# A change to a kernel

A Trainium2 kernel in Tile. Each change is traced through the code before it is run; then its result is given, and at the end why.

## The inputs

The reference program's inputs, by name, type and shape:

~~~text
x: float32 [8, 48, 48, 192]
L0_conv_in_proj_w: float32 [768, 192]
L0_conv_conv_w: float32 [384, 1, 3, 3]
L0_conv_conv_b: float32 [384]
L0_conv_x_proj_w: float32 [4, 44, 384]
L0_conv_dt_w: float32 [4, 384, 12]
L0_conv_dt_bias: float32 [4, 384]
L0_conv_A_logs: float32 [1536, 16]
L0_conv_Ds: float32 [1536]
L0_conv_ln_w: float32 [384]
L0_conv_ln_b: float32 [384]
L0_conv_out_proj_w: float32 [192, 384]
L1_conv_in_proj_w: float32 [4, 768, 192]
L1_conv_conv_w: float32 [4, 384, 1, 3]
L1_conv_conv_b: float32 [4, 384]
L1_conv_x_proj_w: float32 [4, 44, 384]
L1_conv_dt_proj_w: float32 [4, 384, 12]
L1_conv_dt_proj_b: float32 [4, 384]
L1_conv_A_log: float32 [4, 384, 16]
L1_conv_D_skip: float32 [4, 384]
L1_conv_out_proj_w: float32 [4, 192, 384]
~~~

## The kernel

This version passes the check below. Lines that stand in the diff are not repeated here, as marked.

~~~python
from contextlib import ExitStack
import numpy as np
# ... lines 3 to 9 stand in the diff
AF = mybir.ActivationFunctionType
ALU = mybir.AluOpType
PSUM = bass.MemoryType.PSUM
DRAM = bass.MemoryType.DRAM
NIMG = 8
S = 48
L = S * S
C = 192
CP = 96
NM = 2
DI = 384
P = 128
NJ = 3
N = 16
R = 12
E = R + 2 * N
RT = 8
T = RT * S
NC = L // T
# ... lines 29 to 37 stand in the diff
def rows(ap):
    return ap.rearrange("p (a b) -> p a b", b=S)
class Common:
    def __init__(self, ctx, tc):
        self.tc, self.nc = tc, tc.nc
        nc = self.nc
        self.const = ctx.enter_context(tc.tile_pool(name="const", bufs=1))
        self.ps_y = ctx.enter_context(tc.tile_pool(name="ps_y", bufs=1, space=PSUM))
        self.ps_b = ctx.enter_context(tc.tile_pool(name="ps_b", bufs=2, space=PSUM))
# ... lines 47 to 52 stand in the diff
        nc.gpsimd.memset(self.gmat, 1.0 / GROUP)
        g3 = self.gmat.rearrange("p (g c) -> p g c", c=GROUP)
        ng = CP // GROUP
        nc.gpsimd.affine_select(
            out=g3, in_=g3, compare_op=ALU.is_ge, fill=0.0,
            base=0, pattern=[[-GROUP, ng], [0, GROUP]], channel_multiplier=1,
        )
        nc.gpsimd.affine_select(
            out=g3, in_=g3, compare_op=ALU.is_ge, fill=0.0,
# ... lines 62 to 69 stand in the diff
        self.nc.vector.tensor_scalar(a, a, -1.0, None, ALU.mult)
# ... lines 71 to 105 stand in the diff
        bc = self.bcd.tile([2, N, T], F32, tag="bc", name="bc")
        bt = pool.tile([P, 2, TB, E], F32, tag="bt", name="bt", bufs=2)
        for i, item in enumerate(pair):
            wts = item["wts"]
            ps = self.work("xd_ps")
            psv = rows(ps[:E, :T])
            for j in range(NJ):
# ... lines 113 to 118 stand in the diff
            yield
            ps = self.work("bt_ps")
            for b in range(TB):
                nc.tensor.transpose(
                    ps[:, b * E : (b + 1) * E], xd[:, b * P : (b + 1) * P], self.ident[:E, :E]
                )
# ... lines 125 to 147 stand in the diff
            for j in range(NJ):
                nc.tensor.transpose(
                    ps[:, j * P : (j + 1) * P], du[:, j, b * P : (b + 1) * P], self.ident
# ... lines 151 to 174 stand in the diff
            a, views = decay()
            for s in range(NS):
                n, j = divmod(g * NS + s, NJ)
                dst, src = views(a[:, s, :], item["dt"][:, j, :])
                nc.scalar.activation(dst, src, AF.Exp, scale=item["A"][:, j, n : n + 1])
            das[f] = a
        def fetch(f):
            i, g = divmod(f, NG)
            if g % NJ == 0:
                ccs[i, g // NJ] = self.spread(pool, items[i]["bc"], g // NJ * 2)
        def weigh(f):
            i, g = divmod(f, NG)
            item = items[i]
            p, r = divmod(g, NJ)
            todo = [(n, b) for n in (2 * p, 2 * p + 1) if n not in direct for b in range(TB)]
            for n, b in todo[r * len(todo) // NJ : (r + 1) * len(todo) // NJ]:
                if b == 0:
                    bts[i, n] = pool.tile([P, TB, DI], F32, tag="bT", name="bT", bufs=3)
                nc.scalar.activation(
                    bts[i, n][:, b, :], item["dtu"][:, b, :], AF.Copy,
                    scale=item["bt"][:, b, R + n : R + n + 1],
                )
        def place(f):
            i, g = divmod(f, NG)
            item = items[i]
            ps = self.ps_b.tile([P, 1024], F32, tag="b", name="b")
            segs = [divmod(g * NS + s, NJ) for s in range(NS)]
            for s, (n, j) in enumerate(segs):
                for b in range(TB):
                    to = s * T + b * P
                    if n in direct:
                        of = item["bt"][:, b, R + n : R + n + 1].to_broadcast((P, P))
                    else:
                        of = bts[i, n][:, b, j * P : (j + 1) * P]
                    nc.tensor.transpose(ps[:, to : to + P], of, self.ident)
            bps[f] = ps
        def multiply(f):
            i, g = divmod(f, NG)
            ps = bps[f]
            segs = [divmod(g * NS + s, NJ) for s in range(NS)]
            own = [s for s, (n, j) in enumerate(segs) if n in direct]
            if own:
                lo, hi = own[0], own[-1] + 1
                b = ps[:, lo * T : hi * T]
                j = segs[lo][1]
                du = items[i]["du"][:, j : j + hi - lo, :].rearrange("p j t -> p (j t)")
                nc.vector.tensor_tensor(b, b, du, ALU.mult)
        def gather(f):
            i, g = divmod(f, NG)
            cc = ccs[i, g // NJ]
            h = hs[f]
            k = g % NJ
            c = cc if k == 1 else cc[:, k // 2, :].unsqueeze(1).to_broadcast((P, NS, T))
            nc.gpsimd.tensor_tensor(h, h, c, ALU.mult)
        def add(f):
# ... lines 230 to 249 stand in the diff
                    nc.tensor.transpose(
                        ps[:, b * P : (b + 1) * P], yt[:, b, j * P : (j + 1) * P], self.ident
# ... lines 252 to 265 stand in the diff
            fetch(f)
            weigh(f)
        decays(0)
        decays(1)
# ... lines 270 to 282 stand in the diff
                fetch(f + LEAD)
# ... lines 284 to 316 stand in the diff
        nc.scalar.dma_start(t, w[name])
        return t
    win, cw, cb, xp, dtw, dtb = [load(n) for n in ("in", "conv_w", "conv_b", "xp", "dtw", "dtb")]
    A, D, lnw, lnb, wout = [load(n) for n in ("A", "D", "ln_w", "ln_b", "out")]
    cm.negative_exp(A)
    diag = wp.tile([P, NJ * 9, P], F32, name="l0_diag")
    cm.diagonals(diag, cw.rearrange("p j k -> p (j k)"))
    dsum = wp.tile([P, NJ], F32, name="l0_dsum")
    nc.vector.tensor_tensor(dsum, D[:, 0, :], D[:, 1, :], ALU.add)
    nc.vector.tensor_tensor(dsum, dsum, D[:, 2, :], ALU.add)
# ... lines 327 to 458 stand in the diff
        v = v[:, 2 * stage : 2 * stage + 2]
        t = wp.tile(list(v.shape), F32, name=f"s{stage}_{name}")
        nc.scalar.dma_start(t, v)
        return t
    cb, xp, dtw, dtb = [load(n) for n in ("conv_b", "xp", "dtw", "dtb")]
    A, D, wout = [load(n) for n in ("A", "D", "out")]
# ... lines 465 to 477 stand in the diff
        nc.scalar.dma_start(winz[:, d], v[:, :, DI:])
        for k in range(K):
            for m in range(NM):
                nc.vector.tensor_tensor(taps[:, d, k, m, :], wx[:, d, m, :], cw[:, d, k, :], ALU.mult)
    das = [wp.tile([P, NS, T], F32, name=f"s{stage}_da{i}") for i in range(4)]
# ... lines 483 to 591 stand in the diff
        return np.moveaxis(v, -1, 0)
    def model(v):
        v = v.reshape(*v.shape[:-2], NM, CP, v.shape[-1])
        return np.moveaxis(v, -2, 0)
    t = {}
    t["x"] = a["x"].reshape(NIMG, L, NM, CP).transpose(0, 3, 2, 1)
    g = lambda n: a["L0_conv_" + n]
    t["w0_in"] = model(g("in_proj_w").T)
    t["w0_conv_w"] = np.moveaxis(inner(g("conv_w").reshape(DI, 9).T), 1, 2)
    t["w0_conv_b"] = inner(g("conv_b"))
    t["w0_xp"] = np.moveaxis(inner(g("x_proj_w")), 2, 3)
    t["w0_dtw"] = g("dt_w").transpose(2, 0, 1)
    t["w0_dtb"] = inner(g("dt_bias"))
    t["w0_A"] = np.moveaxis(inner(g("A_logs").reshape(4, DI, N).transpose(0, 2, 1)), 2, 3)
    t["w0_D"] = inner(g("Ds").reshape(4, DI))
    t["w0_ln_w"] = inner(g("ln_w"))
    t["w0_ln_b"] = inner(g("ln_b"))
    t["w0_out"] = np.moveaxis(inner(g("out_proj_w")), 1, 2)
    g = lambda n: a["L1_conv_" + n]
    t["w1_in"] = model(g("in_proj_w").transpose(0, 2, 1))
    t["w1_conv_w"] = g("conv_w").reshape(4, DI, 3).transpose(0, 2, 1)[None]
    t["w1_conv_b"] = inner(g("conv_b"))
    t["w1_xp"] = np.moveaxis(inner(g("x_proj_w")), 2, 3)
    t["w1_dtw"] = g("dt_proj_w").transpose(2, 0, 1)
    t["w1_dtb"] = inner(g("dt_proj_b"))
    t["w1_A"] = np.moveaxis(inner(g("A_log").transpose(0, 2, 1)), 2, 3)
    t["w1_D"] = inner(g("D_skip"))
    t["w1_out"] = np.moveaxis(inner(g("out_proj_w")), 2, 3)
    return {k: np.ascontiguousarray(v) for k, v in t.items()}
def kernel(**inputs):
    import concourse.bacc as _bacc
    from concourse.bass_utils import run_bass_kernel_spmd as _run
    t = laid_out({k: np.asarray(v) for k, v in inputs.items()})
    nc = _bacc.Bacc("TRN2", target_bir_lowering=False, num_devices=1)
    aps = {
        k: nc.dram_tensor(f"in_{k}", v.shape, mybir.dt.from_np(v.dtype), kind="ExternalInput").ap()
        for k, v in t.items()
    }
    out = nc.dram_tensor("out_0", (NIMG, CP, NM, L), F32, kind="ExternalOutput").ap()
    w0 = {k[3:]: v for k, v in aps.items() if k.startswith("w0_")}
    w1 = {k[3:]: v for k, v in aps.items() if k.startswith("w1_")}
    with tile.TileContext(nc) as tc:
        whole(tc, aps["x"], out, w0, w1)
    r = _run(nc, [{f"in_{k}": v for k, v in t.items()}], core_ids=[0])
    y = r.results[0]["out_0"]
    return y.transpose(0, 3, 2, 1).reshape(NIMG, S, S, C)
~~~

## The check

Each version is built for the chip and then run in the instruction-level simulator with its race detector on. The run must end, and the outputs must be finite and agree with the reference within bounds. A version can fail by a data race, a semaphore race, a deadlock, NaN or inf, wrong values, a read of memory that it has not written, or a refusal by the build. The simulator fills memory that was never written with NaN and refuses most reads of bytes that still belong to an earlier tile. Tile gives a tile its slot at its first write; tiles of one tag take their slots in the order in which the code first writes them, while other ready work may be reordered; a deadlock over slots is found when the kernel is built.

## Change 1, to the kernel above

~~~diff
--- before.py
+++ after.py
@@ -3,7 +3,6 @@
 import concourse.bass as bass
 import concourse.tile as tile
 from concourse import mybir
-from concourse.bass import ds
 from concourse.masks import make_identity
 from concourse._compat import with_exitstack
 F32 = mybir.dt.float32
@@ -29,9 +28,10 @@
 TB = T // P
 NS = 2
 NG = N * NJ // NS
-DIRECT = ((3, 9, 13), (1, 3, 5, 9, 11, 13))
+MID = 10
 LEAD = 4
 GROUP = 6
+DIRECT = ((3, 9, 13), (1, 3, 5, 9, 11, 13))
 def mirrored(ap):
     (pstep, pnum), (step, num) = ap.ap
     return bass.AP(ap.tensor, ap.offset + (num - 1) * step, [(pstep, pnum), (-step, num)])
@@ -47,6 +47,8 @@
         self.ps_w = ctx.enter_context(tc.tile_pool(name="ps_w", bufs=1, space=PSUM))
         self.dram = ctx.enter_context(tc.tile_pool(name="dram", bufs=1, space=DRAM))
         self.bcd = ctx.enter_context(tc.tile_pool(name="bcd", bufs=3, space=DRAM))
+        self.scanning = False
+        self.later = []
         self.ident = self.const.tile([P, P], F32, name="ident")
         make_identity(nc, self.ident)
         self.gmat = self.const.tile([CP, CP], F32, name="gmat")
@@ -62,8 +64,8 @@
             base=GROUP - 1, pattern=[[GROUP, ng], [0, GROUP]], channel_multiplier=-1,
         )
     def work(self, name):
-        return self.ps_w.tile([P, 512], F32, tag="wk", name=name)
-    def free(self, name):
+        if self.scanning:
+            return self.ps_w.tile([P, 512], F32, tag="wk", name=name)
         return self.ps_b.tile([P, 1024], F32, tag="b", name=name)
     def negative_exp(self, a):
         self.nc.scalar.activation(a, a, AF.Exp)
@@ -71,35 +73,25 @@
     def diagonals(self, out, w):
         for i in range(w.shape[1]):
             self.nc.vector.tensor_scalar(out[:, i, :], self.ident, w[:, i : i + 1], None, ALU.mult)
-    def group_stats(self, pool, halves, eps):
+    def group_norm(self, pool, st, scale, shift, eps):
         nc = self.nc
-        st = pool.tile([CP, NM, NC, 6], F32, tag="gn_st", name="gn_st")
-        mv = pool.tile([CP, NM, 2], F32, tag="gn_mv", name="gn_mv")
+        mv = pool.tile([CP, NM, 2], F32, tag="gn_mv", name="gn_mv", bufs=2)
         for m in range(NM):
-            for c in range(NC):
-                nc.vector.bn_stats(st[:, m, c, :], halves[m][:, c * T : (c + 1) * T])
             nc.vector.bn_aggr(mv[:, m, :], st[:, m].rearrange("p c s -> p (c s)"))
-        mean = pool.tile([CP, NM], F32, tag="gn_mean", name="gn_mean")
+        mean = pool.tile([CP, NM], F32, tag="gn_mean", name="gn_mean", bufs=2)
         ps = self.work("gn_ps")
         nc.tensor.matmul(ps[:CP, :NM], self.gmat, mv[:, :, 0], start=True, stop=True)
         nc.vector.tensor_copy(mean, ps[:CP, :NM])
-        d = pool.tile([CP, NM], F32, tag="gn_d", name="gn_d")
+        yield
+        d = pool.tile([CP, NM], F32, tag="gn_d", name="gn_d", bufs=2)
         nc.vector.tensor_tensor(d, mv[:, :, 0], mean, ALU.subtract)
         nc.vector.tensor_tensor(d, d, d, ALU.mult)
         nc.vector.tensor_tensor(d, d, mv[:, :, 1], ALU.add)
-        ps2 = self.work("gn_ps2")
-        nc.tensor.matmul(ps2[:CP, :NM], self.gmat, d, start=True, stop=True)
-        rstd = pool.tile([CP, NM], F32, tag="gn_rstd", name="gn_rstd")
-        nc.vector.tensor_scalar(rstd, ps2[:CP, :NM], eps, None, ALU.add)
-        nc.scalar.activation(rstd, rstd, AF.Sqrt)
-        nc.vector.reciprocal(rstd, rstd)
-        return mean, rstd
-    def in_proj(self, ps, w, j, rhs):
-        to = rows(ps[:, :T])
-        for m in range(NM):
-            self.nc.tensor.matmul(
-                to, w[:, m, j * P : (j + 1) * P], rhs(m), start=(m == 0), stop=(m == NM - 1)
-            )
+        ps = self.work("gn_ps2")
+        nc.tensor.matmul(ps[:CP, :NM], self.gmat, d, start=True, stop=True)
+        nc.vector.tensor_scalar(scale, ps[:CP, :NM], eps, -0.5, ALU.add, ALU.pow)
+        nc.vector.scalar_tensor_tensor(shift, mean, -1.0, scale, ALU.mult, ALU.mult)
+        yield
     def project(self, pool, pair):
         nc = self.nc
         dt = pool.tile([P, 2, NJ, T], F32, tag="dt", name="dt", bufs=2)
@@ -113,6 +105,8 @@
                 nc.tensor.matmul(
                     psv, wts["xp"][:, j, :], item["u"](j), start=(j == 0), stop=(j == NJ - 1)
                 )
+                if j + 1 < NJ:
+                    yield True
             xd = pool.tile([E, T], F32, tag="xd", name="xd", bufs=1)
             nc.scalar.copy(xd, ps[:E, :T])
             nc.sync.dma_start(bc[i], xd[R + N : E, :])
@@ -125,23 +119,26 @@
             nc.scalar.copy(bt[:, i].rearrange("p b e -> p (b e)"), ps[:, : TB * E])
             yield
             for j in range(NJ):
-                pd = self.work("dt_ps")
+                ps = self.work("dt_ps")
                 nc.tensor.matmul(
-                    pd[:, :T], wts["dtw"][:, j * P : (j + 1) * P], xd[:R, :], start=True, stop=True
+                    ps[:, :T], wts["dtw"][:, j * P : (j + 1) * P], xd[:R, :], start=True, stop=True
                 )
                 nc.vector.tensor_scalar(
-                    dt[:, i, j, :], pd[:, :T], wts["dtb"][:, j : j + 1], None, ALU.add
+                    dt[:, i, j, :], ps[:, :T], wts["dtb"][:, j : j + 1], None, ALU.add
                 )
                 yield
             item.update(dt=dt[:, i], bt=bt[:, i], bc=bc[i])
         nc.scalar.activation(dt, dt, AF.Softplus)
         yield
+    def product(self, pool, item):
+        nc = self.nc
+        item["du"] = du = pool.tile([P, NJ, T], F32, tag="du", name="du", bufs=2)
+        for j in range(NJ):
+            nc.gpsimd.tensor_tensor(
+                rows(du[:, j, :]), rows(item["dt"][:, j, :]), item["u"](j), ALU.mult
+            )
     def turned(self, pool, item):
-        nc = self.nc
-        du = pool.tile([P, NJ, T], F32, tag="du", name="du", bufs=2)
-        for j in range(NJ):
-            nc.gpsimd.tensor_tensor(rows(du[:, j, :]), rows(item["dt"][:, j, :]), item["u"](j), ALU.mult)
-        yield
+        nc, du = self.nc, item["du"]
         dtu = pool.tile([P, TB, DI], F32, tag="dtu", name="dtu", bufs=2)
         for b in range(TB):
             ps = self.work("du_ps")
@@ -151,24 +148,30 @@
                 )
             nc.scalar.copy(dtu[:, b, :], ps[:, :DI])
             yield
-        item.update(du=du, dtu=dtu)
+        item["dtu"] = dtu
     def spread(self, pool, bc, n):
-        t = pool.tile([P, 2, T], F32, tag="cc", name="cc", bufs=4)
+        t = pool.tile([P, 2, T], F32, tag="cc", name="cc", bufs=3)
         row = bc[n : n + 2, :]
         src = bass.AP(row.tensor, row.offset, [(0, P), (1, 2 * T)])
         self.nc.sync.dma_start(t.rearrange("p n t -> p (n t)"), src)
         return t
-    def stream(self, pool, items, direct, begin, decay, scan, finish):
+    def stream(self, pool, items, direct, begin, decay, scan, finish, slots, pace):
         nc = self.nc
         total = len(items) * NG
         das, bts, ccs, bps, hs = {}, {}, {}, {}, {}
-        work = []
-        def advance():
-            if work:
+        work, later = [], self.later
+        state = dict(credit=0.0, held=None)
+        def advance(queue):
+            while queue:
+                if state["held"] is None and queue is work:
+                    queue.sort(key=lambda w: w[0])
                 try:
-                    next(work[0])
+                    state["held"] = queue if next(queue[0][1]) else None
+                    return True
                 except StopIteration:
-                    work.pop(0)
+                    state["held"] = None
+                    queue.pop(0)
+            return False
         def decays(f):
             i, g = divmod(f, NG)
             item = items[i]
@@ -230,20 +233,19 @@
             i, g = divmod(f, NG)
             item = items[i]
             if g == 0:
-                item["y"] = self.ps_y.tile([P, NJ, 512], F32, tag="y", name="y")
+                item["sum"] = self.ps_y.tile([P, NJ, 512], F32, tag="y", name="y")
             h = hs.pop(f)
             for s in range(NS):
                 n, j = divmod(g * NS + s, NJ)
                 for b in range(TB):
                     nc.tensor.matmul(
-                        item["y"][:, b, j * P : (j + 1) * P], h[:, s, b * P : (b + 1) * P],
+                        item["sum"][:, b, j * P : (j + 1) * P], h[:, s, b * P : (b + 1) * P],
                         self.ident, is_transpose=True, skip_group_check=True,
                         start=(n == 0 and j == 0), stop=(n == N - 1 and j == NJ - 1),
                     )
-        def back(item):
+        def leave(item):
             yt = pool.tile([P, TB, DI], F32, tag="yt", name="yt", bufs=1)
-            nc.scalar.copy(yt, item["y"][:, :, :DI])
-            yield
+            nc.scalar.copy(yt, item["sum"][:, :, :DI])
             def y(j):
                 ps = self.work("yb_ps")
                 for b in range(TB):
@@ -252,14 +254,23 @@
                     )
                 return ps
             item["y"] = y
-            yield from finish(item)
+            return finish(item)
         def prepare(p):
             yield from begin(p)
             yield from self.project(pool, items[2 * p : 2 * p + 2])
-        guard = self.tc.manual_schedule(engines=None)
-        guard.__enter__()
+        def slot():
+            state["credit"] = min(state["credit"] + pace, 2.0)
+            queue = state["held"]
+            if queue is None:
+                queue = later if state["credit"] >= 1.0 and later else work
+            if queue is later:
+                state["credit"] -= 1.0
+            if not advance(queue):
+                advance(later if queue is work else work)
+        self.scanning = True
         for _ in prepare(0):
             pass
+        self.product(pool, items[0])
         for _ in self.turned(pool, items[0]):
             pass
         for f in range(LEAD):
@@ -270,13 +281,12 @@
         place(0)
         for f in range(total + 2):
             i, g = divmod(f, NG)
-            if g == 0 and i + 1 < len(items):
-                if i % 2 == 0:
-                    work.append(self.turned(pool, items[i + 1]))
-                    if i + 2 < len(items):
-                        work.append(prepare(i // 2 + 1))
-                else:
-                    work.append(self.turned(pool, items[i + 1]))
+            if g == 0 and i % 2 == 0 and i + 2 < len(items):
+                work.append((f + NG + MID - 1, prepare(i // 2 + 1)))
+            if g == MID and i + 1 < len(items):
+                self.product(pool, items[i + 1])
+            if g == MID + 1 and i + 1 < len(items):
+                work.append((f + NG - MID - LEAD - 1, self.turned(pool, items[i + 1])))
             if f + 2 < total:
                 decays(f + 2)
             if f + LEAD < total:
@@ -284,33 +294,31 @@
                 weigh(f + LEAD)
             if f + 1 < total:
                 place(f + 1)
+            for _ in range(2, slots):
+                slot()
             if f < total:
-                h = pool.tile([P, NS, T], F32, tag="h", name="h", bufs=5)
+                h = pool.tile([P, NS, T], F32, tag="h", name="h", bufs=4)
                 hs[f] = h
                 multiply(f)
                 scan(items[i], g, h, das.pop(f), bps.pop(f))
             if 1 <= f <= total:
                 gather(f - 1)
-            if g < 2 and i > 0 or g > 4:
+            slot()
+            if g < 2 and i > 0 or g > 3:
                 add(f - 2)
-            elif g == 4:
-                for e in (f - 4, f - 3, f - 2):
-                    add(e)
+            elif g == 3:
+                add(f - 3)
+                add(f - 2)
             if g == 1 and i > 0:
-                work.insert(0, back(items[i - 1]))
-            advance()
-            if g % 4 == 3:
-                advance()
-        while work:
-            advance()
-        guard.__exit__(None, None, None)
-def image(ap, b):
-    return ap[b]
+                work.append((f + NG // 2, leave(items[i - 1])))
+            slot()
+        while advance(work) or advance(later):
+            pass
+        self.scanning = False
 @with_exitstack
-def layer0(ctx, cm, x, x2, w):
+def layer0(ctx, cm, x, x2, w, norm):
     tc, nc = cm.tc, cm.nc
     wp = ctx.enter_context(tc.tile_pool(name="l0_w", bufs=1))
-    big = ctx.enter_context(tc.tile_pool(name="l0_big", bufs=1))
     pool = ctx.enter_context(tc.tile_pool(name="l0_p", bufs=2))
     def load(name):
         t = wp.tile(list(w[name].shape), F32, name=f"l0_{name}")
@@ -327,132 +335,211 @@
     nc.vector.tensor_tensor(dsum, dsum, D[:, 3, :], ALU.add)
     ones = wp.tile([P, P], F32, name="l0_ones")
     nc.gpsimd.memset(ones, 1.0 / DI)
-    for b in range(NIMG):
-        xn = big.tile([CP, NM, L], F32, name="xn")
-        nc.sync.dma_start(xn, image(x, b))
-        mean, rstd = cm.group_stats(pool, [xn[:, m, :] for m in range(NM)], 1e-5)
+    pad = wp.tile([P, S + 2, S + 2], F32, name="pad")
+    nc.gpsimd.memset(pad, 0.0)
+    u = wp.tile([P, NJ, L], F32, name="u")
+    acc = wp.tile([P, NJ, L], F32, name="acc")
+    carry = wp.tile([P, N * NJ], F32, name="carry")
+    vs = [cm.dram.tile([P, NJ, L], F32, name=f"v{b}") for b in range(NIMG)]
+    def piece(b, c):
+        xc = pool.tile([CP, NM, T], F32, tag="xc", name="xc", bufs=4)
+        nc.sync.dma_start(xc, x[b][:, :, c * T : (c + 1) * T])
+        return xc
+    def normed(xc, gn, out=None):
+        out = xc if out is None else out
         for m in range(NM):
-            nc.vector.tensor_scalar(
-                xn[:, m, :], xn[:, m, :], mean[:, m : m + 1], rstd[:, m : m + 1],
-                ALU.subtract, ALU.mult,
+            nc.scalar.activation(
+                out[:, m, :], xc[:, m, :], AF.Identity,
+                scale=gn[:, 0, m : m + 1], bias=gn[:, 1, m : m + 1],
             )
-        u = big.tile([P, NJ, L], F32, name="u")
+    gns, done = {}, set()
+    def prologue(b):
+        gn = gns[b] = pool.tile([CP, 2, NM], F32, tag="gn", name="gn", bufs=3)
+        st = pool.tile([CP, NM, NC, 6], F32, tag="gn_st", name="gn_st", bufs=2)
+        for c in range(NC):
+            xc = piece(b, c)
+            yield
+            for m in range(NM):
+                nc.vector.bn_stats(st[:, m, c, :], xc[:, m, :])
+            yield
+        yield from cm.group_norm(pool, st, gn[:, 0], gn[:, 1], 1e-5)
         for j in range(NJ):
-            pad = pool.tile([P, S + 2, S + 2], F32, tag="dt", name="pad", bufs=2)
-            nc.gpsimd.memset(pad, 0.0)
+            nxt = piece(b, 0)
             for c in range(NC):
-                ps = cm.free("xi_ps")
-                cm.in_proj(ps, win, j, lambda m: rows(xn[:, m, c * T : (c + 1) * T]))
+                xc, nxt = nxt, piece(b, c + 1) if c + 1 < NC else None
+                normed(xc, gn)
+                yield
+                ps = cm.work("xi_ps")
+                for m in range(NM):
+                    nc.tensor.matmul(
+                        ps[:, :T], win[:, m, j * P : (j + 1) * P], xc[:, m, :],
+                        start=(m == 0), stop=(m == NM - 1),
+                    )
                 nc.vector.tensor_copy(
-                    pad[:, 1 + c * RT : 1 + (c + 1) * RT, 1 : S + 1],
-                    ps[:, :T].rearrange("p (r q) -> p r q", q=S),
-                )
+                    pad[:, 1 + c * RT : 1 + (c + 1) * RT, 1 : S + 1], rows(ps[:, :T])
+                )
+                yield
             for c in range(NC):
-                ps = cm.free("cv_ps")
+                ps = cm.work("cv_ps")
                 for k in range(9):
                     ky, kx = divmod(k, 3)
                     nc.tensor.matmul(
-                        ps[:, :T].rearrange("p (r q) -> p r q", q=S),
-                        diag[:, j * 9 + k, :],
+                        rows(ps[:, :T]), diag[:, j * 9 + k, :],
                         pad[:, c * RT + ky : (c + 1) * RT + ky, kx : kx + S],
                         start=(k == 0), stop=(k == 8),
                     )
-                nc.scalar.activation(
-                    u[:, j, c * T : (c + 1) * T], ps[:, :T], AF.Silu, bias=cb[:, j : j + 1]
-                )
-        acc = big.tile([P, NJ, L], F32, name="acc")
-        carry = pool.tile([P, N * NJ], F32, tag="carry", name="carry", bufs=1)
-        def seen(t, j, k, c):
-            order = "p (h w) -> p h w" if k % 2 == 0 else "p (h w) -> p w h"
-            return t[:, j, :].rearrange(order, w=S)[:, c * RT : (c + 1) * RT, :]
-        items = []
+                    if k < 8:
+                        yield True
+                v = pool.tile([P, T], F32, tag="v", name="v", bufs=2)
+                nc.scalar.activation(v, ps[:, :T], AF.Identity, bias=cb[:, j : j + 1])
+                nc.sync.dma_start(vs[b][:, j, c * T : (c + 1) * T], v)
+                yield
+        done.add(b)
+    def enter(b):
+        assert b in done
+        nc.sync.dma_start(u, vs[b])
+        if cm.scanning:
+            for _ in range(16):
+                yield
+        nc.scalar.activation(u, u, AF.Silu)
+        yield
+    def tail(b, c):
+        cs = slice(c * T, (c + 1) * T)
+        a = acc[:, :, cs]
+        gn = gns[b]
+        xr = piece(b, c)
+        ps = cm.work("mu_ps")
+        for j in range(NJ):
+            nc.tensor.matmul(ps[:, :T], ones, a[:, j, :], start=(j == 0), stop=(j == NJ - 1))
+            if j + 1 < NJ:
+                yield True
+        nc.vector.tensor_tensor(
+            a, a, ps[:, :T].unsqueeze(1).to_broadcast((P, NJ, T)), ALU.subtract
+        )
+        yield
+        sq = pool.tile([P, NJ, T], F32, tag="z", name="sq", bufs=1)
+        nc.scalar.activation(sq, a, AF.Square)
+        xc = pool.tile([CP, NM, T], F32, tag="xc", name="xn", bufs=4)
+        normed(xr, gn, xc)
+        yield
+        ps = cm.work("var_ps")
+        for j in range(NJ):
+            nc.tensor.matmul(ps[:, :T], ones, sq[:, j, :], start=(j == 0), stop=(j == NJ - 1))
+            if j + 1 < NJ:
+                yield True
+        nc.vector.tensor_scalar(ps[:, :T], ps[:, :T], 1e-6, -0.5, ALU.add, ALU.pow)
+        nc.vector.tensor_tensor(a, a, ps[:, :T].unsqueeze(1).to_broadcast((P, NJ, T)), ALU.mult)
+        yield
+        z = pool.tile([P, NJ, T], F32, tag="z", name="z", bufs=1)
+        for j in range(NJ):
+            ps = cm.work("z_ps")
+            for m in range(NM):
+                nc.tensor.matmul(
+                    ps[:, :T], win[:, m, DI + j * P : DI + (j + 1) * P], xc[:, m, :],
+                    start=(m == 0), stop=(m == NM - 1),
+                )
+                if m == 0:
+                    yield True
+            nc.scalar.copy(z[:, j, :], ps[:, :T])
+            nc.scalar.activation(
+                a[:, j, :], a[:, j, :], AF.Identity,
+                bias=lnb[:, j : j + 1], scale=lnw[:, j : j + 1],
+            )
+            yield
+        nc.scalar.activation(z, z, AF.Silu)
+        for j in range(NJ):
+            nc.gpsimd.tensor_tensor(a[:, j, :], a[:, j, :], z[:, j, :], ALU.mult)
+        yield
+        yield
+        if c == 0:
+            gns[b, 1] = pool.tile([CP, NM, NC, 6], F32, tag="x2_st", name="x2_st", bufs=2)
+        st = gns[b, 1]
+        for m in range(NM):
+            ps = cm.work("o_ps")
+            for j in range(NJ):
+                nc.tensor.matmul(
+                    ps[:CP, :T], wout[:, j, m * CP : (m + 1) * CP], a[:, j, :],
+                    start=(j == 0), stop=(j == NJ - 1),
+                )
+                if j + 1 < NJ:
+                    yield True
+            nc.vector.tensor_tensor(xr[:, m, :], xr[:, m, :], ps[:CP, :T], ALU.add)
+            nc.vector.bn_stats(st[:, m, c, :], xr[:, m, :])
+            yield
+        nc.sync.dma_start(x2[b][:, :, cs], xr)
+        if c == NC - 1:
+            yield from cm.group_norm(pool, st, norm[:, b, 0], norm[:, b, 1], 1e-5)
+        done.add((b, c))
+    def seen(t, j, k, c):
+        order = "p (h w) -> p h w" if k % 2 == 0 else "p (h w) -> p w h"
+        return t[:, j, :].rearrange(order, w=S)[:, c * RT : (c + 1) * RT, :]
+    items = []
+    for b in range(NIMG):
         for k in range(4):
             rev = k >= 2
             order = range(NC - 1, -1, -1) if rev else range(NC)
             for n, c in enumerate(order):
-                items.append(dict(k=k, c=c, reverse=rev, start=(n == 0), A=A[:, k]))
-        def begin(p):
-            for item in items[2 * p : 2 * p + 2]:
-                k, c = item["k"], item["c"]
-                item["wts"] = dict(xp=xp[:, k], dtw=dtw[:, k, :], dtb=dtb[:, k, :])
-                item["u"] = lambda j, k=k, c=c: seen(u, j, k, c)
-            yield from ()
-        def decay():
-            return pool.tile([P, NS, T], F32, tag="a", name="a", bufs=4), lambda a, dt: (a, dt)
-        def scan(item, g, h, a, b):
-            order = mirrored if item["reverse"] else (lambda v: v)
-            if item["start"] and g == 0:
-                nc.gpsimd.memset(carry, 0.0)
-            for s in range(NS):
-                at = g * NS + s
-                nc.vector.tensor_tensor_scan(
-                    order(h[:, s, :]), order(a[:, s, :]), order(b[:, s * T : (s + 1) * T]),
-                    carry[:, at : at + 1], ALU.mult, ALU.add,
-                )
+                items.append(dict(
+                    b=b, k=k, c=c, reverse=rev, start=(n == 0), last=(n == NC - 1), A=A[:, k],
+                    wts=dict(xp=xp[:, k], dtw=dtw[:, k, :], dtb=dtb[:, k, :]),
+                    u=lambda j, k=k, c=c: seen(u, j, k, c),
+                ))
+    per = 4 * NC
+    def begin(p):
+        if 2 * p % per == 0:
+            yield from enter(2 * p // per)
+    def decay():
+        return pool.tile([P, NS, T], F32, tag="a", name="a", bufs=4), lambda a, dt: (a, dt)
+    def scan(item, g, h, a, b):
+        order = mirrored if item["reverse"] else (lambda v: v)
+        if item["start"] and g == 0:
+            nc.gpsimd.memset(carry, 0.0)
+        for s in range(NS):
+            at = g * NS + s
+            nc.vector.tensor_tensor_scan(
+                order(h[:, s, :]), order(a[:, s, :]), order(b[:, s * T : (s + 1) * T]),
+                carry[:, at : at + 1], ALU.mult, ALU.add,
+            )
+        if not item["last"]:
             nc.gpsimd.tensor_copy(
                 carry[:, g * NS : (g + 1) * NS], h[:, :, 0 if item["reverse"] else T - 1]
             )
-        def finish(item):
-            k, c, y = item["k"], item["c"], item["y"]
-            for j in range(NJ):
-                yj = rows(y(j)[:, :T])
-                a = seen(acc, j, k, c)
-                if k == 0:
-                    nc.vector.scalar_tensor_tensor(
-                        a, seen(u, j, k, c), dsum[:, j : j + 1], yj, ALU.mult, ALU.add
-                    )
-                else:
-                    nc.vector.tensor_tensor(a, a, yj, ALU.add)
-                yield
-        cm.stream(pool, items, DIRECT[0], begin, decay, scan, finish)
-        rs = pool.tile([P, L], F32, tag="dt", name="rs", bufs=2)
+    def finish(item):
+        b, k, c, y = item["b"], item["k"], item["c"], item["y"]
+        for j in range(NJ):
+            yj = rows(y(j)[:, :T])
+            a = seen(acc, j, k, c)
+            if k == 0:
+                nc.vector.scalar_tensor_tensor(
+                    a, seen(u, j, k, c), dsum[:, j : j + 1], yj, ALU.mult, ALU.add
+                )
+            else:
+                nc.vector.tensor_tensor(a, a, yj, ALU.add)
+            yield
+    tails = {}
+    def closing(item):
+        b, k, c = item["b"], item["k"], item["c"]
+        if k == 0 and b > 0:
+            while (b - 1, c) not in done:
+                yield next(tails[b - 1], None)
+        yield from finish(item)
+        if k == 3 and item["last"]:
+            tails[b] = meanwhile(b)
+            cm.later.append((0, tails[b]))
+    def meanwhile(b):
         for c in range(NC):
-            a = acc[:, :, c * T : (c + 1) * T]
-            pm = cm.free("mu_ps")
-            for j in range(NJ):
-                nc.tensor.matmul(pm[:, :T], ones, a[:, j, :], start=(j == 0), stop=(j == NJ - 1))
-            nc.vector.tensor_tensor(
-                a, a, pm[:, :T].unsqueeze(1).to_broadcast((P, NJ, T)), ALU.subtract
-            )
-            sq = pool.tile([P, NJ, T], F32, tag="yt", name="sq", bufs=1)
-            nc.scalar.activation(sq, a, AF.Square)
-            pv = cm.free("var_ps")
-            for j in range(NJ):
-                nc.tensor.matmul(pv[:, :T], ones, sq[:, j, :], start=(j == 0), stop=(j == NJ - 1))
-            nc.vector.tensor_scalar(rs[:, c * T : (c + 1) * T], pv[:, :T], 1e-6, None, ALU.add)
-        nc.scalar.activation(rs, rs, AF.Sqrt)
-        nc.vector.reciprocal(rs, rs)
-        for c in range(NC):
-            cs = slice(c * T, (c + 1) * T)
-            a = acc[:, :, cs]
-            xr = pool.tile([CP, NM, T], F32, tag="cc", name="xr", bufs=4)
-            nc.sync.dma_start(xr, image(x, b)[:, :, cs])
-            z = pool.tile([P, NJ, T], F32, tag="du", name="z", bufs=2)
-            for j in range(NJ):
-                ps = cm.free("z_ps")
-                cm.in_proj(ps, win, NJ + j, lambda m: rows(xn[:, m, cs]))
-                nc.scalar.activation(z[:, j, :], ps[:, :T], AF.Silu)
-            nc.vector.tensor_tensor(a, a, rs[:, cs].unsqueeze(1).to_broadcast((P, NJ, T)), ALU.mult)
-            for j in range(NJ):
-                nc.scalar.activation(
-                    a[:, j, :], a[:, j, :], AF.Identity,
-                    bias=lnb[:, j : j + 1], scale=lnw[:, j : j + 1],
-                )
-            nc.vector.tensor_tensor(a, a, z, ALU.mult)
-            for m in range(NM):
-                ps = cm.free("o_ps")
-                for j in range(NJ):
-                    nc.tensor.matmul(
-                        ps[:CP, :T], wout[:, j, m * CP : (m + 1) * CP], a[:, j, :],
-                        start=(j == 0), stop=(j == NJ - 1),
-                    )
-                nc.vector.tensor_tensor(xr[:, m, :], xr[:, m, :], ps[:CP, :T], ALU.add)
-            nc.sync.dma_start(image(x2, b)[:, :, cs], xr)
+            yield from tail(b, c)
+        if b + 2 < NIMG:
+            yield from prologue(b + 2)
+    for _ in prologue(0):
+        pass
+    if NIMG > 1:
+        cm.later.append((0, prologue(1)))
+    cm.stream(pool, items, DIRECT[0], begin, decay, scan, closing, 2, 0.4)
 @with_exitstack
-def layer1_stage(ctx, cm, stage, src, x2, dst, w):
+def layer1_stage(ctx, cm, stage, src, x2, dst, w, norm):
     tc, nc = cm.tc, cm.nc
     wp = ctx.enter_context(tc.tile_pool(name=f"s{stage}_w", bufs=1))
-    big = ctx.enter_context(tc.tile_pool(name=f"s{stage}_big", bufs=1))
     pool = ctx.enter_context(tc.tile_pool(name=f"s{stage}_p", bufs=2))
     def load(name):
         v = w[name]
@@ -465,13 +552,13 @@
     cm.negative_exp(A)
     K = 3
     taps = wp.tile([CP, 2, K, NM, DI], F32, name=f"s{stage}_taps")
+    winz = wp.tile([CP, 2, NM, DI], F32, name=f"s{stage}_winz")
     cw = pool.tile([CP, 2, K, DI], F32, tag="uz", name="cw", bufs=2)
     v = w["conv_w"][:, 2 * stage : 2 * stage + 2]
     nc.scalar.dma_start(
         cw.rearrange("p d k e -> p (d k e)"), bass.AP(v.tensor, v.offset, [(0, CP), (1, 2 * K * DI)])
     )
     wx = pool.tile([CP, 2, NM, DI], F32, tag="uz", name="wx", bufs=2)
-    winz = wp.tile([CP, 2, NM, DI], F32, name=f"s{stage}_winz")
     for d in range(2):
         v = w["in"][:, 2 * stage + d]
         nc.scalar.dma_start(wx[:, d], v[:, :, :DI])
@@ -483,109 +570,128 @@
     for da in das:
         nc.gpsimd.memset(da.rearrange("p n (s t) -> p (n s) t", t=S)[:, :, 0], 0.0)
     PAD = K - 1
-    xn = big.tile([CP, NM, S, S + 2 * PAD], F32, name="xn")
-    nc.gpsimd.memset(xn, 0.0)
-    for b in range(NIMG):
-        raw = big.tile([CP, NM, L], F32, name="raw")
-        nc.sync.dma_start(raw, image(src, b))
-        if stage == 0:
-            mean, rstd = cm.group_stats(pool, [raw[:, m, :] for m in range(NM)], 1e-5)
+    xns = [wp.tile([CP, NM, RT, S + 2 * PAD], F32, name=f"s{stage}_xn{i}") for i in range(2)]
+    for xn in xns:
+        nc.gpsimd.memset(xn, 0.0)
+    def lines(xn, m, d, k):
+        r = xn[:, m]
+        if d == 0:
+            return r[:, :, PAD - k : PAD - k + S]
+        v = r[:, :, PAD + k : PAD + k + S]
+        part, seqs, (step, num) = v.ap
+        return bass.AP(v.tensor, v.offset + (num - 1) * step, [part, seqs, (-step, num)])
+    raws = {}
+    def fetch(b):
+        raws[b] = wp.tile([CP, NM, L], F32, tag="raw", name="raw")
+        nc.sync.dma_start(raws[b], src[b])
+    def begin(p):
+        b, c = divmod(p, NC)
+        xn = xns[p % 2]
         for m in range(NM):
             to = xn[:, m, :, PAD : PAD + S]
-            of = raw[:, m, :].rearrange("p (b a) -> p a b", a=S)
+            of = raws[b][:, m, :].rearrange("p (b a) -> p a b", a=S)[:, c * RT : (c + 1) * RT, :]
             if stage == 0:
                 nc.vector.tensor_scalar(
-                    to, of, mean[:, m : m + 1], rstd[:, m : m + 1], ALU.subtract, ALU.mult
+                    to, of, norm[:, b, 0, m : m + 1], norm[:, b, 1, m : m + 1], ALU.mult, ALU.add
                 )
             else:
                 nc.vector.tensor_copy(to, of)
-        def lines(m, c, d, k):
-            r = xn[:, m, c * RT : (c + 1) * RT, :]
-            if d == 0:
-                return r[:, :, PAD - k : PAD - k + S]
-            v = r[:, :, PAD + k : PAD + k + S]
-            part, seqs, (step, num) = v.ap
-            return bass.AP(v.tensor, v.offset + (num - 1) * step, [part, seqs, (-step, num)])
-        def begin(c):
-            uz = pool.tile([P, 2, 2 * NJ, T], F32, tag="uz", name="uz", bufs=2)
-            for d in range(2):
+        if c == NC - 1 and b + 1 < NIMG:
+            fetch(b + 1)
+        yield
+        uz = pool.tile([P, 2, 2 * NJ, T], F32, tag="uz", name="uz", bufs=2)
+        for d in range(2):
+            for j in range(NJ):
+                ps = cm.work("xc_ps")
+                for k in range(K):
+                    for m in range(NM):
+                        nc.tensor.matmul(
+                            rows(ps[:, :T]), taps[:, d, k, m, j * P : (j + 1) * P],
+                            lines(xn, m, d, K - 1 - k),
+                            start=(k == 0 and m == 0), stop=(k == K - 1 and m == NM - 1),
+                        )
+                        if k < K - 1 or m < NM - 1:
+                            yield True
+                nc.scalar.activation(uz[:, d, j, :], ps[:, :T], AF.Identity, bias=cb[:, d, j : j + 1])
+                yield
+            for j in range(NJ):
+                ps = cm.work("z_ps")
+                for m in range(NM):
+                    nc.tensor.matmul(
+                        rows(ps[:, :T]), winz[:, d, m, j * P : (j + 1) * P], lines(xn, m, d, 0),
+                        start=(m == 0), stop=(m == NM - 1),
+                    )
+                    if m == 0:
+                        yield True
+                nc.scalar.copy(uz[:, d, NJ + j, :], ps[:, :T])
+                yield
+        nc.scalar.activation(uz, uz, AF.Silu)
+        for d in range(2):
+            items[2 * p + d].update(
+                u=lambda j, d=d: rows(uz[:, d, j, :]), own=uz[:, d, :NJ, :], z=uz[:, d, NJ:, :]
+            )
+        yield
+    turn = [0]
+    def decay():
+        da = das[turn[0] % len(das)]
+        turn[0] += 1
+        return da, lambda a, dt: (rows(a)[:, :, 1:], rows(dt)[:, :, 1:])
+    def scan(item, g, h, a, b):
+        flat = "p n t -> p (n t)"
+        nc.vector.tensor_tensor_scan(
+            h.rearrange(flat), a.rearrange(flat), b[:, : NS * T], 0.0, ALU.mult, ALU.add
+        )
+    def finish(item):
+        b, d, c, y, u, z = (item[n] for n in ("b", "d", "c", "y", "own", "z"))
+        cs = slice(c * T, (c + 1) * T)
+        for j in range(NJ):
+            nc.vector.scalar_tensor_tensor(
+                u[:, j, :], u[:, j, :], D[:, d, j : j + 1], y(j)[:, :T], ALU.mult, ALU.add
+            )
+            nc.gpsimd.tensor_tensor(z[:, j, :], z[:, j, :], u[:, j, :], ALU.mult)
+            yield
+        if d == 0:
+            return
+        gated = (item["other"]["z"], z)
+        o = pool.tile([CP, NM, T], F32, tag="o", name="o", bufs=1)
+        if stage == 1:
+            nc.sync.dma_start(o, x2[b][:, :, cs])
+        for m in range(NM):
+            ps = cm.work("o_ps")
+            for e in range(2):
                 for j in range(NJ):
-                    ps = cm.work("xc_ps")
-                    for k in range(K):
-                        for m in range(NM):
-                            nc.tensor.matmul(
-                                rows(ps[:, :T]), taps[:, d, k, m, j * P : (j + 1) * P],
-                                lines(m, c, d, K - 1 - k),
-                                start=(k == 0 and m == 0), stop=(k == K - 1 and m == NM - 1),
-                            )
-                    nc.scalar.activation(uz[:, d, j, :], ps[:, :T], AF.Identity, bias=cb[:, d, j : j + 1])
-                    yield
-                for j in range(NJ):
-                    ps = cm.work("z_ps")
-                    cm.in_proj(ps, winz[:, d], j, lambda m: lines(m, c, d, 0))
-                    nc.scalar.copy(uz[:, d, NJ + j, :], ps[:, :T])
-                    yield
-            nc.scalar.activation(uz, uz, AF.Silu)
-            for d in range(2):
-                item = items[2 * c + d]
-                item["wts"] = dict(xp=xp[:, d], dtw=dtw[:, d, :], dtb=dtb[:, d, :])
-                item["z"] = uz[:, d, NJ:, :]
-                item["gate"] = uz[:, d, :NJ, :]
-                item["u"] = lambda j, d=d: rows(uz[:, d, j, :])
-            yield
-        turn = [0]
-        def decay():
-            da = das[turn[0] % len(das)]
-            turn[0] += 1
-            return da, lambda a, dt: (rows(a)[:, :, 1:], rows(dt)[:, :, 1:])
-        def scan(item, g, h, a, b):
-            flat = "p n t -> p (n t)"
-            nc.vector.tensor_tensor_scan(
-                h.rearrange(flat), a.rearrange(flat), b[:, : NS * T], 0.0, ALU.mult, ALU.add
-            )
-        def finish(item):
-            d, c, y, u, z = (item[n] for n in ("d", "c", "y", "gate", "z"))
-            cs = slice(c * T, (c + 1) * T)
-            for j in range(NJ):
-                nc.vector.scalar_tensor_tensor(
-                    u[:, j, :], u[:, j, :], D[:, d, j : j + 1], y(j)[:, :T], ALU.mult, ALU.add
-                )
-                nc.gpsimd.tensor_tensor(z[:, j, :], z[:, j, :], u[:, j, :], ALU.mult)
-                yield
-            if d == 0:
-                return
-            gated = (item["other"]["z"], z)
-            o = pool.tile([CP, NM, T], F32, tag="o", name="o", bufs=1)
-            if stage == 1:
-                nc.sync.dma_start(o, image(x2, b)[:, :, cs])
-            for m in range(NM):
-                ps = cm.work("o_ps")
-                for e in range(2):
-                    for j in range(NJ):
-                        nc.tensor.matmul(
-                            ps[:CP, :T], wout[:, e, j, m * CP : (m + 1) * CP], gated[e][:, j, :],
-                            start=(e == 0 and j == 0), stop=(e == 1 and j == NJ - 1),
-                        )
-                if stage == 0:
-                    nc.scalar.copy(o[:, m, :], ps[:CP, :T])
-                else:
-                    nc.vector.tensor_tensor(o[:, m, :], o[:, m, :], ps[:CP, :T], ALU.add)
-                yield
-            nc.sync.dma_start(image(dst, b)[:, :, cs], o)
-        items = []
+                    nc.tensor.matmul(
+                        ps[:CP, :T], wout[:, e, j, m * CP : (m + 1) * CP], gated[e][:, j, :],
+                        start=(e == 0 and j == 0), stop=(e == 1 and j == NJ - 1),
+                    )
+                    if e == 0 or j < NJ - 1:
+                        yield True
+            if stage == 0:
+                nc.scalar.copy(o[:, m, :], ps[:CP, :T])
+            else:
+                nc.vector.tensor_tensor(o[:, m, :], o[:, m, :], ps[:CP, :T], ALU.add)
+            yield
+        nc.sync.dma_start(dst[b][:, :, cs], o)
+    items = []
+    for b in range(NIMG):
         for c in range(NC):
             for d in range(2):
-                items.append(dict(d=d, c=c, reverse=False, A=A[:, d]))
+                items.append(dict(
+                    b=b, d=d, c=c, A=A[:, d], wts=dict(xp=xp[:, d], dtw=dtw[:, d, :], dtb=dtb[:, d, :])
+                ))
             items[-1]["other"] = items[-2]
-        cm.stream(pool, items, DIRECT[1], begin, decay, scan, finish)
+    fetch(0)
+    cm.stream(pool, items, DIRECT[1], begin, decay, scan, finish, 3, 0.0)
 @with_exitstack
 def whole(ctx, tc, x, out, w0, w1):
     cm = Common(ctx, tc)
-    x2 = cm.dram.tile([NIMG, CP, NM, L], F32, name="x2")
-    xw = cm.dram.tile([NIMG, CP, NM, L], F32, name="xw")
-    layer0(cm, x, x2, w0)
-    layer1_stage(cm, 0, x2, None, xw, w1)
-    layer1_stage(cm, 1, xw, x2, out, w1)
+    x2 = [cm.dram.tile([CP, NM, L], F32, name=f"x2_{b}") for b in range(NIMG)]
+    xw = [cm.dram.tile([CP, NM, L], F32, name=f"xw_{b}") for b in range(NIMG)]
+    norm = cm.const.tile([CP, NIMG, 2, NM], F32, name="norm")
+    with tc.manual_schedule(engines=None):
+        layer0(cm, [x[b] for b in range(NIMG)], x2, w0, norm)
+        layer1_stage(cm, 0, x2, None, xw, w1, norm)
+        layer1_stage(cm, 1, xw, x2, [out[b] for b in range(NIMG)], w1, norm)
 def laid_out(a):
     def inner(v):
         v = v.reshape(*v.shape[:-1], NJ, P)
~~~

### Trace

1. Hunks in order.
- Imports and constants: `ds` goes, `MID = 10` arrives.
- `Common`: `scanning` and `later` added. `work` now picks tag `wk` (1 bank) while scanning, else tag `b` (2 banks).
- `group_norm`: a generator writing scale and shift, using `ALU.pow`.
- `project`: gains `yield True`. `product` is split out of `turned`. `cc` goes from 4 to 3 bufs, `h` from 5 to 4.
- `stream`: deadline-sorted `work`, a `later` queue with credit, and `leave`, which copies `sum` to `yt` at once.
- `layer0`: one stream over 8 images, with a single `u`, `acc`, `carry`, `pad`; DRAM `v{b}`; `prologue`, `enter`, `tail`, `closing`.
- `layer1_stage`: one stream over images, with two `xn` tiles and one `raw`.
- `whole`: per-image DRAM tiles, `norm`, one manual schedule.

2. PSUM. `ps_y` takes 3 banks, `ps_b` 2 × 2, `ps_w` 1, which makes 8. Could two generators each hold the only `wk` tile? A `yield True` sets `state["held"]`, and `slot` takes `queue = state["held"]` first. `closing` passes on the True that it gets from `next(tails[b - 1], None)`. That closes it unless such a `next` ends one tail chunk and opens the next.

3. SBUF in layer 0, bytes per partition, rounded to 32.
- Const: 512 + 384 + 128 = 1024.
- Weights and fixed tiles: win 6144, cw 128, cb 32, xp 2112, dtw 6144, dtb 64, A 768, D 64, lnw and lnb 64, wout 2304, diag 13824, dsum 32, ones 512, pad 10016, u and acc 55296, carry 192. Sum 97696.
- Pool: xc 12288, gn 96, statistics 1152, mv/mean/d 192, v 3072, z 4608, a 12288, h 12288, dt 18432, bt 2112, xd 1536, du 9216, dtu 9216, yt 4608, cc 9216, bT 13824. Sum 114144.
- Total 212864. The Trainium skill's SBUF page gives about 208 KiB usable, or 212992. It fits by 128 bytes.

4. Slots of `h`, 4 bufs. At g = 3, h(f) is written while h(f-3), h(f-2), h(f-1) live: four tiles. Then `add(f - 3)` and `add(f - 2)` release two. In `cc`, `fetch(f + 4)` with f+4 = 3m comes before `gather(f - 1)`, index 3m-5, group m-2. Groups m-2, m-1, m make three, so both counts are exact and hold.

5. `ps_y`, one slot. `add` of the old item's last h runs at g = 1, then `leave` copies `sum`; the next `sum` is first written at g = 3. `yt` has one slot, so an item's `finish` must end within 24 trips. In layer 0 that is 48 slots. The heaviest case is `closing` at k = 0 with `tail`: 3 (mean), 1, 3 (variance), 6 (z), 2, 6 (output) = 21 yields, plus 3 for `finish`, 3 for `turned` and 7 or 8 for half of a `project`. About 35 fit in 48, since tail work done by `later` counts too.

6. Is `assert b in done` met? `prologue`: 12 + 2 + 3 × (12 + 54) = 212 yields. Pace 0.4 over 22 items of 48 slots gives about 422. A chain `tails[b]` needs 6 × 21 + 2 + 212 = 340. Met, and the queue is empty near the end of each image.

7. `carry`: the last item skips the copy and `start` resets it to zero. `acc`: `while (b - 1, c) not in done` orders the tail's reads ahead of the next image's first write to that chunk. For `gn`, images b and b+1 are live and b+2 is made after tail b has ended; 3 bufs serve.

8. `u` is now one tile for all images. Who reads it last for image b-1, and when does `enter(b)` overwrite it? `enter` issues `nc.sync.dma_start(u, vs[b])` at its first `next`. It sits in `begin(p)` when `2 * p % per == 0`, per = 24. For b = 1, p = 12.
   `prepare(12)` is appended at `g == 0 and i % 2 == 0` with i//2+1 = 12: i = 22, f = 528, deadline 528 + 33.
   The readers for items 22 and 23: projection ran during item 20. `product(items[22])` ran at i = 21, g = 10. `product(items[23])` runs at `g == MID` of i = 22, f = 538. It reads `item["u"](j)`, which is `seen(u, j, 3, 0)`.

9. Does anything hold `prepare(12)` back until f = 538? The deadline only sorts; it is no start time. At f = 528 the earlier entries of `work` are `leave` from item 21, g = 1 (3 yields) and `turned` from g = 12 of that count or so (3 yields), both spent in the 20-odd slots since. Correction: `turned` is appended at `MID + 1`, g = 11; 26 slots remain, with the same result. `later` held only `prologue(1)`, 212 yields, and is empty after about item 6. So the first slot at f = 528 calls `next` on `prepare(12)`, and the DMA into `u` is traced ten trips before the read.
   Even for b ≥ 2 with `later` nonempty, a held convolution run is 9 slots and drives the credit negative, so `work` gets its turn within the 20 slots.

10. Consequence. Tile orders by trace order: `product(items[23])` waits for the DMA and reads image 1's `v` instead of image 0's `u`. In `enter`, `for _ in range(16): yield` then delays `nc.scalar.activation(u, u, AF.Silu)`. After 16 slots (8 trips) Silu may already be traced by f = 538; either way the values belong to image 1. They are finite and written, and the read waits for the DMA, so neither a race nor NaN arises. `du` of item 23 (k = 3, c = 0) is wrong, hence `dtu`, h and y for 384 of 2304 positions of direction 3. It repeats for images 1 to 6 at items 47, 71 and so on; image 7 is spared. `dt`, B and C of item 23 stay right, having been projected earlier. The error enters `acc`, the LayerNorm, x2, the group statistics and both layer 1 stages.

11. Other reads of `u`: `finish` at k = 0 runs early in the image and is safe. The first item of image b has `product` at i = 24b-1, g = 10, after `prepare`: 17 + 15 yields plus 9 for other entries, against 68 slots with `later` empty.

12. Layer 1. `own` and `z` come from `uz`, 2 bufs, a new tile per pair. `xns[p % 2]` alternates, and halo columns stay zero as only `PAD : PAD + S` is written. `raws[b]` is refetched after the last chunk's copies are traced. `ALU.pow` writes fp32 to PSUM from VectorE with one PSUM input, which the skill's PSUM page allows.

13. Weighing. Space, slots and banks hold by exact counts. The one fault is the early overwrite of `u`, certain on the traced order, silent for the build and the race detector. Its visibility depends on how much direction 3's scan weighs against the bound, which the printed lines do not give; a whole chunk driven by another image's input should exceed it. The forecast is finite wrong values.

Verdict before the run: it gives wrong values (chance of passing: 17 in 100).

### Result

The version was refused by the build.

~~~text
ValueError: Not enough space for pool "l0_p" with 111.46875 kb per partition, max_allocated=0 in MemoryType.SB. There was 111.4375 kb per partition left
  Pool allocated at kernel.py:322
  line 740, in kernel: whole(tc, aps["x"], out, w0, w1)
~~~

## Trying a fix

Pool `l0_p` asks 111.46875 kb, step 3's 114144 bytes; 111.4375 kb, or 114112, is left: 32 short. Step 3 counted 98720 outside it, so its 128 spare bytes hid a difference of 160. The change's `bufs=2` on `gn_mv`, `gn_mean` and `gn_d` buys nothing: the `group_norm` calls never overlap. One buffer each frees 96 bytes.

Two hidden faults are mended too. Step 9's DMA must wait for `product` of the previous image's last item. In `layer1_stage`, `prepare` starts at g = 0 and writes a third `uz` in its seventh slot, at g = 2, before `finish` of the pair two back reads that buffer; `finish` also needs the `wk` bank which that write must free. Starting at g = 2 lets the earlier deadline of `leave` win.

~~~diff
--- before.py
+++ after.py
@@ -76,13 +76,13 @@
     def group_norm(self, pool, st, scale, shift, eps):
         nc = self.nc
-        mv = pool.tile([CP, NM, 2], F32, tag="gn_mv", name="gn_mv", bufs=2)
+        mv = pool.tile([CP, NM, 2], F32, tag="gn_mv", name="gn_mv", bufs=1)
         for m in range(NM):
             nc.vector.bn_aggr(mv[:, m, :], st[:, m].rearrange("p c s -> p (c s)"))
-        mean = pool.tile([CP, NM], F32, tag="gn_mean", name="gn_mean", bufs=2)
+        mean = pool.tile([CP, NM], F32, tag="gn_mean", name="gn_mean", bufs=1)
         ps = self.work("gn_ps")
         nc.tensor.matmul(ps[:CP, :NM], self.gmat, mv[:, :, 0], start=True, stop=True)
         nc.vector.tensor_copy(mean, ps[:CP, :NM])
         yield
-        d = pool.tile([CP, NM], F32, tag="gn_d", name="gn_d", bufs=2)
+        d = pool.tile([CP, NM], F32, tag="gn_d", name="gn_d", bufs=1)
         nc.vector.tensor_tensor(d, mv[:, :, 0], mean, ALU.subtract)
         nc.vector.tensor_tensor(d, d, d, ALU.mult)
@@ -282,6 +282,6 @@
         for f in range(total + 2):
             i, g = divmod(f, NG)
-            if g == 0 and i % 2 == 0 and i + 2 < len(items):
-                work.append((f + NG + MID - 1, prepare(i // 2 + 1)))
+            if g == 2 and i % 2 == 0 and i + 2 < len(items):
+                work.append((f + NG + MID - 3, prepare(i // 2 + 1)))
             if g == MID and i + 1 < len(items):
                 self.product(pool, items[i + 1])
@@ -398,4 +398,6 @@
     def enter(b):
         assert b in done
+        while b > 0 and "du" not in items[b * per - 1]:
+            yield
         nc.sync.dma_start(u, vs[b])
         if cm.scanning:
~~~

The pool falls to 114048 bytes, 64 below the space left. Layer 1 counts about 193000 bytes. The waiting `enter` resumes at f = 538 and needs about 38 of the 48 slots before `product` of the next image's first item, with `later` empty by then. Layer 1's `prepare` keeps about 96 slots for about 86 yields. The remaining risk is a slot order or build rule in the much rewritten kernel that no run has reached. Chance of passing: 70 in 100.

The patched version was refused by the build.

~~~text
DOES NOT COMPILE: (TensorScalarPtr: I-215)Source Kernel "kernel:"File "kernel.py",line 92 [INTERNAL_ERROR] [NCC_IXCG864] ISA check failed
 6# 0x000055A5AE7E259B in bin/walrus_driver
[cut]
~~~

### A second try, on top of the first

The first try's fault is gone: pools and slots were accepted, and the refusal now comes from the back end's code generation, which the space error hid. The message, cut at its end, names a `TensorScalarPtr` at line 92. Counting down the diff, with the first patch keeping every line number there, line 92 is `nc.vector.tensor_scalar(scale, ps[:CP, :NM], eps, -0.5, ALU.add, ALU.pow)` in `group_norm`. The old version's add from the same PSUM slice with the same `eps` passed, as did two-operation `tensor_scalar` lines; the likely offender is `ALU.pow`, which the change introduced. `tail` holds the only other use, after `var_ps`. A repair must supply the inverse square root without it: the add, `AF.Sqrt` and `reciprocal`, which the old version used. GpSimd cannot take over, as the operand is in PSUM.

~~~diff
--- before.py
+++ after.py
@@ -90,5 +90,7 @@
         ps = self.work("gn_ps2")
         nc.tensor.matmul(ps[:CP, :NM], self.gmat, d, start=True, stop=True)
-        nc.vector.tensor_scalar(scale, ps[:CP, :NM], eps, -0.5, ALU.add, ALU.pow)
+        nc.vector.tensor_scalar(scale, ps[:CP, :NM], eps, None, ALU.add)
+        nc.scalar.activation(scale, scale, AF.Sqrt)
+        nc.vector.reciprocal(scale, scale)
         nc.vector.scalar_tensor_tensor(shift, mean, -1.0, scale, ALU.mult, ALU.mult)
         yield
@@ -430,5 +432,7 @@
             if j + 1 < NJ:
                 yield True
-        nc.vector.tensor_scalar(ps[:, :T], ps[:, :T], 1e-6, -0.5, ALU.add, ALU.pow)
+        nc.vector.tensor_scalar(ps[:, :T], ps[:, :T], 1e-6, None, ALU.add)
+        nc.scalar.activation(ps[:, :T], ps[:, :T], AF.Sqrt)
+        nc.vector.reciprocal(ps[:, :T], ps[:, :T])
         nc.vector.tensor_tensor(a, a, ps[:, :T].unsqueeze(1).to_broadcast((P, NJ, T)), ALU.mult)
         yield
~~~

Both uses of `ALU.pow` go, and the three operations compute the same value with forms the old version built. No tile, yield or slot is added, so the space total and the schedule stay as accepted. In `tail` the steps stay in the fp32 PSUM bank, which ScalarE and VectorE may both write, and end before the next yield. What remains is another refused instruction that this one hid, or wrong values in the simulator, which has not yet run. Chance of passing: 77 in 100.

The patched version passed the check.

The run confirms that the patched version builds and passes; it was not run on a chip. The patch cures the shortage and the refused instruction, giving up the single-instruction `ALU.pow` form. The hunks for `uz` and `u` were not tested alone; while waiting, `enter` spends its slots without work. "Forms the old version built" is false for `tail`: the old version ran the matching `AF.Sqrt` and `reciprocal` on `rs` in SBUF, not in PSUM.

## Why change 1 failed

Two rules decide, both from the build's messages. A pool must fit in what earlier pools leave; the old `layer0` kept its sum down by lending slots, with `pad` and `rs` in tag `dt`, `sq` in `yt` and `z` in `du`. And an operation that the library accepts must still pass the back end's ISA check; the old version took its square roots on ScalarE. The second message names the instruction and its line, not the operation; that `ALU.pow` was at fault rests on the patch, which took out both uses and passed.

On a chip. The build refuses this version, so no program exists and nothing reaches a chip.

The trace in hindsight. Step 3 went wrong at "Total 212864 ... or 212992. It fits by 128 bytes." The limit that it took as exact is one that the skill's SBUF page gives as ≈208 KiB. The message does not tell what holds the 160 bytes. A margin of 128 bytes against an approximate limit should have stayed open as the main risk.

Step 12 passed `ALU.pow` on the PSUM page's rules for dtypes and PSUM inputs. Whether the back end accepts the operation in that instruction is a separate question, which the step did not ask. It also noted that `uz` has 2 bufs without following when the third is first written.

Steps 8 to 10 read the early load into `u` rightly from the traced order. Step 13 was false where it said that space holds by exact counts and that the overwrite of `u` is the one fault. By the first try's trace of `uz`, slots did not hold either, though no run tested that alone. Its "should exceed" the bound was unsupported: how large the difference in values is, no run shows. The refusals came before any value could be computed.

To carry over. When a rewrite adds tiles and buffers until the SBUF sum comes within a few hundred bytes of "≈208 KiB", treat the limit and the count as uncertain by about that much and forecast a refusal as a live outcome, not a fit. Count an operation new to the kernel as a build risk of its own. Where a read of the wrong data gives an error of unknown size, say so and lower the odds of a wrong-values forecast accordingly.
